# A change to a kernel

A Trainium2 kernel in Tile for eight cores. Each change is traced through the code before it is run; then its result is given, and at the end why.

## The inputs

From the reference program:

~~~python
kernel_name = 'mk_rec_standalone_d1_rec_r8_06926e'
_drawn_inputs = setup_float32
def setup_float32(seed: int=0):
    np.random.seed(seed)
    _w = jnp.asarray
    def _rec_inputs():
        import jax
        import jax.numpy as jnp
        _rk = jax.random.key(0)
        r_inputs = -0.000292821 + 1.00034 * jax.random.normal(jax.random.fold_in(_rk, 1), (1024, 32, 64), jnp.float32)
        return r_inputs
    r_inputs = _rec_inputs()
    def _L0_rec_setup():
        import jax, jax.numpy as jnp
        import numpy as np
        B, F_SIZE, DIM = (256, 32, 64)
        LAYER_SIZES = (128, 128)
        def _cin_forward(inputs, Ws, bs):
            batch, _, dim = inputs.shape
            x0 = inputs
            h = inputs
            finals = []
            n_layers = len(Ws)
            for i in range(n_layers):
                H = h.shape[1]
                M = x0.shape[1]
                z = jnp.einsum('bhd,bmd->bhmd', h, x0).reshape(batch, H * M, dim)
                out = jnp.einsum('bcd,oc->bod', z, Ws[i]) + bs[i][None, :, None]
                out = jax.nn.relu(out)
                size = Ws[i].shape[0]
                if i != n_layers - 1:
                    h = out[:, :size // 2, :]
                    finals.append(out[:, size // 2:, :])
                else:
                    finals.append(out)
            result = jnp.concatenate(finals, axis=1)
            return jnp.sum(result, axis=-1)
        key = jax.random.key(0)
        k1, k2, k3 = jax.random.split(key, 3)
        inputs = jax.random.normal(k1, (B, F_SIZE, DIM), dtype=jnp.float32)
        W0 = jax.random.normal(k2, (128, F_SIZE * F_SIZE), dtype=jnp.float32) * 0.03
        b0 = jnp.zeros((128,), dtype=jnp.float32)
        W1 = jax.random.normal(k3, (128, 64 * F_SIZE), dtype=jnp.float32) * 0.03
        b1 = jnp.zeros((128,), dtype=jnp.float32)
        return {'inputs': inputs, 'W0': W0, 'b0': b0, 'W1': W1, 'b1': b1}
    _L0_rec_all = _L0_rec_setup()
    _L0_rec_in = {k: v for k, v in _L0_rec_all.items() if k in ('W0', 'b0', 'W1', 'b1')}
    del _L0_rec_all
    return {'r_inputs': r_inputs, 'L0_rec_W0': _L0_rec_in['W0'], 'L0_rec_b0': _L0_rec_in['b0'], 'L0_rec_W1': _L0_rec_in['W1'], 'L0_rec_b1': _L0_rec_in['b1']}
def setup_float32(seed=0):
    import zlib
    import numpy as np
    out = dict(_drawn_inputs(seed))
    spreads = {'L0_rec_b0': (0.0, 0.1), 'L0_rec_b1': (0.0, 0.1)}
    factors = {}
    for name, (base, spread) in spreads.items():
        noise = np.random.default_rng([zlib.crc32(name.encode()), seed]).standard_normal(out[name].shape)
        drawn = base * np.exp(spread * noise) if base else spread * noise
        out[name] = jnp.asarray(drawn.astype(out[name].dtype))
    for name, factor in factors.items():
        out[name] = (out[name] * factor).astype(out[name].dtype)
    return out
def setup_inputs():
    return {k: jnp.asarray(v).astype(jnp.bfloat16) for k, v in setup_float32(0).items()}
~~~

## The kernel

This version passes the check below.

~~~python
from concourse import mybir
import concourse.bass as bass
BF = mybir.dt.bfloat16
F32 = mybir.dt.float32
AF = mybir.ActivationFunctionType
ALU = mybir.AluOpType
SG = 2048
NSG = 4
GROUPS = [(0, 512), (512, 512), (1024, 1024)] + [(1024 * k, 1024) for k in range(2, 7)] + [(7168, 512), (7680, 512)]
EARLY = 6144 // 64
def input_shard_spec():
    return {"r_inputs": (("core_a", "core_b", "hbm"), None, None)}
def kernel(tc, ins, outs):
    nc = tc.nc
    x, W0, b0, W1, b1 = (ins[k] for k in ("r_inputs", "L0_rec_W0", "L0_rec_b0", "L0_rec_W1", "L0_rec_b1"))
    out = outs[0]
    PS = bass.MemoryType.PSUM
    xd = nc.dram_tensor("xd", [48, 128, 64], BF)
    with (
        tc.tile_pool(name="const", bufs=1) as const,
        tc.tile_pool(name="xp", bufs=2) as xp,
        tc.tile_pool(name="ap", bufs=3) as apool,
        tc.tile_pool(name="zp", bufs=4) as zp,
        tc.tile_pool(name="ps", bufs=1, space=PS) as ps,
    ):
        def view(base, off, dims):
            return bass.AP(base.tensor, base.offset + off, [list(base.ap[0])] + [list(d) for d in dims])
        wh = const.tile([128, 48, 32], BF, name="wh")
        w1s = const.tile([128, 64, 32], BF, name="w1s")
        def stage(eng, lo, hi):
            return (lambda: eng.dma_start(out=xd[0:32, lo:hi, :], in_=x[lo:hi, :, :].rearrange("b m d -> m b d")),
                    lambda: eng.dma_start(out=xd[32:48, lo:hi, :], in_=x[lo:hi, 0:16, :].rearrange("b m d -> m b d")))
        stage(nc.sync, 0, 8)[0]()
        stage(nc.scalar, 0, 8)[1]()
        nc.sync.dma_start(out=wh[:, 0:32, :], in_=W0[:, :].rearrange("o (h m) -> o h m", m=32))
        for f in stage(nc.scalar, 8, 32):
            f()
        for f in stage(nc.gpsimd, 32, 64) + stage(nc.gpsimd, 64, 128):
            f()
        ones = const.tile([128, 128], BF, name="ones")
        ident = const.tile([128, 128], BF, name="ident")
        nc.vector.memset(ones[:], 1.0)
        nc.gpsimd.affine_select(out=ident[:], in_=ones[:], pattern=[[-1, 128]], base=0, channel_multiplier=1,
                                compare_op=ALU.is_equal, fill=0.0)
        flat = xd[:, :, :].rearrange("m b d -> m (b d)")
        def src(row, dims, n, col):
            return bass.AP(flat.tensor, flat.offset + row * 8192 + col, [[8192 * s, c] for s, c in dims] + [[1, n]])
        xt = {}
        def alloc_x(k):
            xt[k] = dict(S=xp.tile([128, 4, SG], BF, name="S"), U=xp.tile([128, SG], BF, name="U"),
                         D=xp.tile([128, 512], BF, name="D"), E=xp.tile([128, 512], BF, name="E"))
        def load_u(eng, k, lo, hi):
            for c in range(4):
                eng.dma_start(out=xt[k]["U"][32 * c:32 * c + 32, lo:hi], in_=src(0, [(1, 4), (4, 8)], hi - lo, SG * k + lo))
        def load_s(eng, k, lo, hi):
            for t in range(4):
                eng.dma_start(out=xt[k]["S"][:, t, lo:hi], in_=src(t, [(1, 16), (4, 8)], hi - lo, SG * k + lo))
        def load_de(eng, k):
            for name, row in (("D", 0), ("E", 16)):
                a = bass.AP(flat.tensor, flat.offset + row * 8192 + SG * k, [[512, 4], [8192, 32], [1, 512]])
                eng.dma_start(out=xt[k][name][:], in_=a)
        alloc_x(0)
        load_u(nc.scalar, 0, 0, 512)
        load_s(nc.sync, 0, 0, 512)
        load_de(nc.sync, 0)
        load_u(nc.sync, 0, 512, SG)
        load_s(nc.sync, 0, 512, SG)
        bias16 = const.tile([128, 2], BF, name="bias16")
        bias = const.tile([128, 2], F32, name="bias")
        nc.scalar.dma_start(out=bias16[:, 0:1], in_=b0[:].unsqueeze(1))
        nc.scalar.dma_start(out=bias16[:, 1:2], in_=b1[:].unsqueeze(1))
        nc.scalar.dma_start(out=w1s[:], in_=W1[:, :].rearrange("o (h m) -> o h m", m=32))
        alloc_x(1)
        load_u(nc.sync, 1, 0, SG)
        load_s(nc.sync, 1, 0, SG)
        load_de(nc.sync, 1)
        wm = const.tile([128, 32, 48], BF, name="wm")
        nc.vector.tensor_copy(wm[:, :, 0:32], wh[:, 0:32, :])
        nc.vector.tensor_copy(wm[:, :, 32:48], wh[:, 0:32, 0:16])
        nc.vector.tensor_copy(wh[:, 32:48, :], wh[:, 0:16, :])
        sp = const.tile([128, 4, 4, 32], BF, name="sp")
        whf = wh[:].rearrange("o h m -> o (h m)")
        wmf = wm[:].rearrange("o h m -> o (h m)")
        for t in range(4):
            nc.vector.tensor_tensor(sp[:, t].rearrange("o c (r a) -> o c r a", a=8), view(wmf, t, [[4, 4], [49, 4], [196, 8]]),
                                    view(whf, 32 * t, [[128, 4], [33, 4], [132, 8]]), op=ALU.add)
        nc.vector.tensor_scalar_mul(sp[:, 0, 0, :], sp[:, 0, 0, :], 0.5)
        spl = const.tile([128, 4, 32], BF, name="spl")
        nc.vector.tensor_copy(spl[:], view(wmf, 16, [[0, 4], [49, 32]]))
        nc.vector.tensor_copy(bias[:], bias16[:])
        l0 = const.tile([128, 5, 128], BF, name="l0")
        l1 = const.tile([128, 16, 128], BF, name="l1")
        wps = ps.tile([128, 512], F32, name="wps", tag="o10")
        for t in range(4):
            nc.tensor.matmul(wps[:, 128 * t:128 * t + 128], sp[:, t].rearrange("o c r -> o (c r)"), ident[:], start=True, stop=True)
        nc.scalar.copy(l0[:, 0:4, :], wps[:].rearrange("p (j o) -> p j o", o=128))
        wps2 = ps.tile([128, 128], F32, name="wps2", tag="o11")
        nc.tensor.matmul(wps2[:], spl[:].rearrange("o r s -> o (r s)"), ident[:], start=True, stop=True)
        nc.scalar.copy(l0[:, 4, :], wps2[:])
        w1d = const.tile([128, 64, 48], BF, name="w1d")
        nc.gpsimd.tensor_copy(w1d[:, :, 0:32], w1s[:])
        nc.gpsimd.tensor_copy(w1d[:, :, 32:48], w1s[:, :, 0:16])
        w1f = w1d[:].rearrange("o h m -> o (h m)")
        w1p = const.tile([128, 4, 4, 16, 8], BF, name="w1p")
        for i in range(4):
            nc.gpsimd.tensor_copy(w1p[:, i], view(w1f, 48 * i, [[1, 4], [193, 16], [4, 8]]))
            wq = ps.tile([128, 512], F32, name="wq", tag="o1%d" % i)
            for t in range(4):
                nc.tensor.matmul(wq[:, 128 * t:128 * t + 128], w1p[:, i, t].rearrange("o h m -> o (h m)"), ident[:], start=True, stop=True)
            nc.scalar.copy(l1[:, 4 * i:4 * i + 4, :], wq[:].rearrange("p (j o) -> p j o", o=128))
        s0 = const.tile([128, 128], F32, name="s0")
        s1 = const.tile([128, 128], F32, name="s1")
        def bcast(t, k):
            return t.unsqueeze(1).to_broadcast([128, k, t.shape[1]])
        acc0 = {}
        Aof = {}
        def left(k):
            zl = zp.tile([128, 512], BF, name="zl", tag="zl", bufs=2)
            nc.vector.tensor_mul(zl[:], xt[k]["D"][:], xt[k]["E"][:])
            acc0[k] = [ps.tile([128, 512], F32, name="o0%d" % r, tag="o0%d" % r) for r in range(4)]
            for r in range(4):
                nc.tensor.matmul(acc0[k][r][:], l0[32 * r:32 * r + 32, 4, :], zl[32 * r:32 * r + 32, :], start=True, stop=False)
        def layer0(g):
            c0, n = GROUPS[g]
            k, off = c0 // SG, c0 % SG
            S, U = xt[k]["S"], xt[k]["U"]
            o = acc0[k][off // 512:(off + n) // 512]
            z = zp.tile([128, 4, n], BF, name="z0", tag="z")
            for t in range(0, 4, 1024 // n):
                e = t + 1024 // n
                if e - t == 1:
                    nc.vector.tensor_mul(z[:, t, :], U[:, off:off + n], S[:, t, off:off + n])
                else:
                    nc.vector.tensor_mul(z[:, t:e, :], bcast(U[:, off:off + n], e - t), S[:, t:e, off:off + n])
            for t in range(4):
                for c in range(n // 512):
                    nc.tensor.matmul(o[c][:], l0[:, t, :], z[:, t, 512 * c:512 * c + 512], start=False, stop=(t == 3))
            hr = apool.tile([128, n], BF, name="hr", tag="hr")
            if g == 0:
                nc.vector.tensor_scalar(hr[0:64, :], o[0][0:64, :], bias[0:64, 0:1], 0.0, op0=ALU.add, op1=ALU.max)
                ho = apool.tile([128, n], BF, name="junk", tag="junk")
            else:
                ho = hr
            for j in range(n // 64):
                b = c0 // 64 + j
                nc.scalar.activation(ho[:, 64 * j:64 * j + 64], o[j // 8][:, 64 * (j % 8):64 * (j % 8) + 64], AF.Relu,
                                     bias=bias[:, 0:1], accum_out=s0[:, b:b + 1])
            A = []
            for i in range(4):
                a = apool.tile([128, n], BF, name="A%d" % i, tag="A%d" % i)
                nc.sync.dma_start(out=a[:], in_=hr[i:64:4, :].unsqueeze(1).to_broadcast([16, 8, n]))
                A.append(a)
            Aof[g] = A
        turn = [0]
        def layer1(g):
            c0, n = GROUPS[g]
            k, off = c0 // SG, c0 % SG
            S = xt[k]["S"]
            A = Aof.pop(g)
            nb = n // 512
            last = g == len(GROUPS) - 1
            o = []
            for c in range(nb):
                o.append(ps.tile([128, 512], F32, name="o1", tag="o1%d" % (turn[0] % 4)))
                turn[0] += 1
            junk = apool.tile([128, n], BF, name="junk", tag="junk")
            for i in range(4):
                z = zp.tile([128, 3, n], BF, name="z1", tag="z")
                zq = zp.tile([128, n], BF, name="zq", tag="zq", bufs=4)
                nc.gpsimd.tensor_mul(zq[:], A[i][:], S[:, 3, off:off + n])
                if g == 0:
                    for t in range(3):
                        nc.vector.tensor_mul(z[:, t, :], A[i][:], S[:, t, off:off + n])
                else:
                    nc.vector.tensor_mul(z[:], bcast(A[i][:], 3), S[:, 0:3, off:off + n])
                for t in range(4):
                    for c in range(nb):
                        rhs = (z[:, t, :] if t < 3 else zq[:])[:, 512 * c:512 * c + 512]
                        nc.tensor.matmul(o[c][:], l1[:, 4 * i + t, :], rhs, start=(i == 0 and t == 0), stop=(i == 3 and t == 3))
            nbat = n // 64
            na = nbat // 2 if last else nbat
            b = c0 // 64
            for j in range(na):
                nc.scalar.activation(junk[:, 64 * j:64 * j + 64], o[j // 8][:, 64 * (j % 8):64 * (j % 8) + 64], AF.Relu,
                                     bias=bias[:, 1:2], accum_out=s1[:, b + j:b + j + 1])
            if last:
                jf = const.tile([128, 4, 64], F32, name="jf")
                nc.vector.tensor_scalar(jf[:], o[0][:, 64 * na:512].rearrange("p (b d) -> p b d", d=64), bias[:, 1:2], 0.0,
                                        op0=ALU.add, op1=ALU.max)
                nc.vector.reduce_sum(s1[:, b + na:b + nbat], jf[:], axis=mybir.AxisListType.X)
        def ship(lo, hi):
            k = hi - lo
            s0b = const.tile([128, k], BF, name="s0b%d" % lo)
            s1b = const.tile([128, k], BF, name="s1b%d" % lo)
            fp = ps.tile([128, 192], F32, name="fp", tag="o00")
            mine = const.tile([k, 192], BF, name="mine%d" % lo)
            every = const.tile([k, 8, 192], BF, name="every%d" % lo)
            nc.vector.tensor_copy(s0b[64:128, :], s0[64:128, lo:hi])
            nc.tensor.matmul(fp[0:k, 0:64], s0b[64:128, :], ident[64:128, 64:128], start=True, stop=True)
            nc.vector.tensor_copy(s1b[:], s1[:, lo:hi])
            nc.tensor.matmul(fp[0:k, 64:192], s1b[:], ident[:], start=True, stop=True)
            nc.vector.tensor_copy(mine[:], fp[0:k, :])
            with tc.collective(replica_groups=[list(range(8))], shared_outs=[every[:]], sems=1) as cc:
                (recv,) = cc.sems
                cc.remote_dma_broadcast_einops(every[:], mine[:], remote_sem=recv, repeat="R p f -> S p R f")
                cc.wait_inc(recv, 16, acquire=[every[:]])
            nc.sync.dma_start(out=out.rearrange("(r p) f -> p r f", r=8)[lo:hi], in_=every[:])
        sgs = [[g for g, (c, n) in enumerate(GROUPS) if c // SG == k] for k in range(NSG)]
        def layer0_sg(k):
            left(k)
            for g in sgs[k]:
                layer0(g)
        layer0_sg(0)
        layer1(0)
        layer0_sg(1)
        for g in sgs[0][1:]:
            layer1(g)
        for k in range(1, NSG):
            if k + 1 < NSG:
                alloc_x(k + 1)
                load_u(nc.sync, k + 1, 0, SG)
                load_s(nc.sync, k + 1, 0, SG)
                load_de(nc.sync, k + 1)
                layer0_sg(k + 1)
            for g in sgs[k]:
                layer1(g)
            if k == 2:
                ship(0, EARLY)
        ship(EARLY, 128)
~~~

## The check

Each version is built for the chip and then run in the instruction-level simulator with its race detector on. The run must end, and the outputs must be finite and agree with the reference within bounds. A version can fail by a data race, a semaphore race, a deadlock, NaN or inf, wrong values, a read of memory that it has not written, or a refusal by the build. The simulator fills memory that was never written with NaN and refuses most reads of bytes that still belong to an earlier tile. Tile gives a tile its slot at its first write; tiles of one tag take their slots in the order in which the code first writes them, while other ready work may be reordered; a deadlock over slots is found when the kernel is built.

## Change 1, to the kernel above

~~~diff
--- before.py
+++ after.py
@@ -18,125 +18,127 @@
     xd = nc.dram_tensor("xd", [48, 128, 64], BF)
     with (
         tc.tile_pool(name="const", bufs=1) as const,
-        tc.tile_pool(name="xp", bufs=2) as xp,
+        tc.tile_pool(name="xp", bufs=3) as xp,
         tc.tile_pool(name="ap", bufs=3) as apool,
         tc.tile_pool(name="zp", bufs=4) as zp,
         tc.tile_pool(name="ps", bufs=1, space=PS) as ps,
     ):
         def view(base, off, dims):
             return bass.AP(base.tensor, base.offset + off, [list(base.ap[0])] + [list(d) for d in dims])
-        wh = const.tile([128, 48, 32], BF, name="wh")
-        w1s = const.tile([128, 64, 32], BF, name="w1s")
-        def stage(eng, lo, hi):
-            return (lambda: eng.dma_start(out=xd[0:32, lo:hi, :], in_=x[lo:hi, :, :].rearrange("b m d -> m b d")),
-                    lambda: eng.dma_start(out=xd[32:48, lo:hi, :], in_=x[lo:hi, 0:16, :].rearrange("b m d -> m b d")))
-        stage(nc.sync, 0, 8)[0]()
-        stage(nc.scalar, 0, 8)[1]()
-        nc.sync.dma_start(out=wh[:, 0:32, :], in_=W0[:, :].rearrange("o (h m) -> o h m", m=32))
-        for f in stage(nc.scalar, 8, 32):
-            f()
-        for f in stage(nc.gpsimd, 32, 64) + stage(nc.gpsimd, 64, 128):
-            f()
-        ones = const.tile([128, 128], BF, name="ones")
-        ident = const.tile([128, 128], BF, name="ident")
-        nc.vector.memset(ones[:], 1.0)
-        nc.gpsimd.affine_select(out=ident[:], in_=ones[:], pattern=[[-1, 128]], base=0, channel_multiplier=1,
-                                compare_op=ALU.is_equal, fill=0.0)
         flat = xd[:, :, :].rearrange("m b d -> m (b d)")
         def src(row, dims, n, col):
             return bass.AP(flat.tensor, flat.offset + row * 8192 + col, [[8192 * s, c] for s, c in dims] + [[1, n]])
         xt = {}
+        U = const.tile([128, 8192], BF, name="U")
         def alloc_x(k):
-            xt[k] = dict(S=xp.tile([128, 4, SG], BF, name="S"), U=xp.tile([128, SG], BF, name="U"),
-                         D=xp.tile([128, 512], BF, name="D"), E=xp.tile([128, 512], BF, name="E"))
-        def load_u(eng, k, lo, hi):
+            xt[k] = dict(S=xp.tile([128, 4, SG], BF, name="S"), D=xp.tile([128, 512], BF, name="D"),
+                         E=xp.tile([128, 512], BF, name="E"))
+        def stage_main(eng, lo, hi):
+            eng.dma_start(out=xd[0:32, lo:hi, :], in_=x[lo:hi, :, :].rearrange("b m d -> m b d"))
+        def stage_dup(eng, lo, hi):
+            eng.dma_start(out=xd[32:48, lo:hi, :], in_=x[lo:hi, 0:16, :].rearrange("b m d -> m b d"))
+        def load_u(eng, lo, hi):
             for c in range(4):
-                eng.dma_start(out=xt[k]["U"][32 * c:32 * c + 32, lo:hi], in_=src(0, [(1, 4), (4, 8)], hi - lo, SG * k + lo))
-        def load_s(eng, k, lo, hi):
-            for t in range(4):
-                eng.dma_start(out=xt[k]["S"][:, t, lo:hi], in_=src(t, [(1, 16), (4, 8)], hi - lo, SG * k + lo))
-        def load_de(eng, k):
+                eng.dma_start(out=U[32 * c:32 * c + 32, lo:hi], in_=src(0, [(1, 4), (4, 8)], hi - lo, lo))
+        def load_s(eng, lo, hi):
+            k = lo // SG
+            for t in range(4):
+                eng.dma_start(out=xt[k]["S"][:, t, lo - SG * k:hi - SG * k], in_=src(t, [(1, 16), (4, 8)], hi - lo, lo))
+        def load_de(eng, k, r0, r1):
             for name, row in (("D", 0), ("E", 16)):
-                a = bass.AP(flat.tensor, flat.offset + row * 8192 + SG * k, [[512, 4], [8192, 32], [1, 512]])
-                eng.dma_start(out=xt[k][name][:], in_=a)
-        alloc_x(0)
-        load_u(nc.scalar, 0, 0, 512)
-        load_s(nc.sync, 0, 0, 512)
-        load_de(nc.sync, 0)
-        load_u(nc.sync, 0, 512, SG)
-        load_s(nc.sync, 0, 512, SG)
+                a = bass.AP(flat.tensor, flat.offset + row * 8192 + SG * k + 512 * r0, [[512, r1 - r0], [8192, 32], [1, 512]])
+                eng.dma_start(out=xt[k][name][32 * r0:32 * r1, :], in_=a)
+        wh = const.tile([128, 48, 32], BF, name="wh")
+        w1s = const.tile([128, 64, 32], BF, name="w1s")
         bias16 = const.tile([128, 2], BF, name="bias16")
         bias = const.tile([128, 2], F32, name="bias")
-        nc.scalar.dma_start(out=bias16[:, 0:1], in_=b0[:].unsqueeze(1))
-        nc.scalar.dma_start(out=bias16[:, 1:2], in_=b1[:].unsqueeze(1))
-        nc.scalar.dma_start(out=w1s[:], in_=W1[:, :].rearrange("o (h m) -> o h m", m=32))
-        alloc_x(1)
-        load_u(nc.sync, 1, 0, SG)
-        load_s(nc.sync, 1, 0, SG)
-        load_de(nc.sync, 1)
-        wm = const.tile([128, 32, 48], BF, name="wm")
-        nc.vector.tensor_copy(wm[:, :, 0:32], wh[:, 0:32, :])
-        nc.vector.tensor_copy(wm[:, :, 32:48], wh[:, 0:32, 0:16])
-        nc.vector.tensor_copy(wh[:, 32:48, :], wh[:, 0:16, :])
-        sp = const.tile([128, 4, 4, 32], BF, name="sp")
-        whf = wh[:].rearrange("o h m -> o (h m)")
-        wmf = wm[:].rearrange("o h m -> o (h m)")
-        for t in range(4):
-            nc.vector.tensor_tensor(sp[:, t].rearrange("o c (r a) -> o c r a", a=8), view(wmf, t, [[4, 4], [49, 4], [196, 8]]),
-                                    view(whf, 32 * t, [[128, 4], [33, 4], [132, 8]]), op=ALU.add)
-        nc.vector.tensor_scalar_mul(sp[:, 0, 0, :], sp[:, 0, 0, :], 0.5)
-        spl = const.tile([128, 4, 32], BF, name="spl")
-        nc.vector.tensor_copy(spl[:], view(wmf, 16, [[0, 4], [49, 32]]))
-        nc.vector.tensor_copy(bias[:], bias16[:])
+        ones = const.tile([128, 128], BF, name="ones")
+        ident = const.tile([128, 128], BF, name="ident")
+        def prologue():
+            alloc_x(0)
+            stage_main(nc.sync, 0, 8)
+            stage_dup(nc.scalar, 0, 8)
+            nc.scalar.dma_start(out=wh[:, 0:32, :], in_=W0[:, :].rearrange("o (h m) -> o h m", m=32))
+            nc.vector.memset(ones[:], 1.0)
+            nc.gpsimd.affine_select(out=ident[:], in_=ones[:], pattern=[[-1, 128]], base=0, channel_multiplier=1,
+                                    compare_op=ALU.is_equal, fill=0.0)
+            nc.gpsimd.dma_start(out=bias16[:, 0:1], in_=b0[:].unsqueeze(1))
+            stage_main(nc.gpsimd, 8, 32)
+            stage_dup(nc.gpsimd, 8, 32)
+            nc.gpsimd.dma_start(out=w1s[:], in_=W1[:, :].rearrange("o (h m) -> o h m", m=32))
+            nc.gpsimd.dma_start(out=bias16[:, 1:2], in_=b1[:].unsqueeze(1))
+            stage_main(nc.gpsimd, 32, 64)
+            stage_dup(nc.gpsimd, 32, 64)
+            load_u(nc.scalar, 0, 512)
+            load_s(nc.sync, 0, 512)
+            load_de(nc.sync, 0, 0, 1)
         l0 = const.tile([128, 5, 128], BF, name="l0")
         l1 = const.tile([128, 16, 128], BF, name="l1")
-        wps = ps.tile([128, 512], F32, name="wps", tag="o10")
-        for t in range(4):
-            nc.tensor.matmul(wps[:, 128 * t:128 * t + 128], sp[:, t].rearrange("o c r -> o (c r)"), ident[:], start=True, stop=True)
-        nc.scalar.copy(l0[:, 0:4, :], wps[:].rearrange("p (j o) -> p j o", o=128))
-        wps2 = ps.tile([128, 128], F32, name="wps2", tag="o11")
-        nc.tensor.matmul(wps2[:], spl[:].rearrange("o r s -> o (r s)"), ident[:], start=True, stop=True)
-        nc.scalar.copy(l0[:, 4, :], wps2[:])
-        w1d = const.tile([128, 64, 48], BF, name="w1d")
-        nc.gpsimd.tensor_copy(w1d[:, :, 0:32], w1s[:])
-        nc.gpsimd.tensor_copy(w1d[:, :, 32:48], w1s[:, :, 0:16])
-        w1f = w1d[:].rearrange("o h m -> o (h m)")
-        w1p = const.tile([128, 4, 4, 16, 8], BF, name="w1p")
-        for i in range(4):
-            nc.gpsimd.tensor_copy(w1p[:, i], view(w1f, 48 * i, [[1, 4], [193, 16], [4, 8]]))
-            wq = ps.tile([128, 512], F32, name="wq", tag="o1%d" % i)
-            for t in range(4):
-                nc.tensor.matmul(wq[:, 128 * t:128 * t + 128], w1p[:, i, t].rearrange("o h m -> o (h m)"), ident[:], start=True, stop=True)
-            nc.scalar.copy(l1[:, 4 * i:4 * i + 4, :], wq[:].rearrange("p (j o) -> p j o", o=128))
+        def weights0():
+            wm = const.tile([128, 32, 48], BF, name="wm")
+            nc.vector.tensor_copy(wm[:, :, 0:32], wh[:, 0:32, :])
+            nc.vector.tensor_copy(wm[:, :, 32:48], wh[:, 0:32, 0:16])
+            nc.vector.tensor_copy(wh[:, 32:48, :], wh[:, 0:16, :])
+            sp = const.tile([128, 4, 4, 32], BF, name="sp")
+            whf = wh[:].rearrange("o h m -> o (h m)")
+            wmf = wm[:].rearrange("o h m -> o (h m)")
+            for t in range(4):
+                nc.vector.tensor_tensor(sp[:, t].rearrange("o c (r a) -> o c r a", a=8), view(wmf, t, [[4, 4], [49, 4], [196, 8]]),
+                                        view(whf, 32 * t, [[128, 4], [33, 4], [132, 8]]), op=ALU.add)
+            nc.vector.tensor_scalar_mul(sp[:, 0, 0, :], sp[:, 0, 0, :], 0.5)
+            spl = const.tile([128, 4, 32], BF, name="spl")
+            nc.vector.tensor_copy(spl[:], view(wmf, 16, [[0, 4], [49, 32]]))
+            wps = ps.tile([128, 512], F32, name="wps", tag="o10")
+            for t in range(4):
+                nc.tensor.matmul(wps[:, 128 * t:128 * t + 128], sp[:, t].rearrange("o c r -> o (c r)"), ident[:], start=True, stop=True)
+            nc.scalar.copy(l0[:, 0:4, :], wps[:].rearrange("p (j o) -> p j o", o=128))
+            wps2 = ps.tile([128, 128], F32, name="wps2", tag="o11")
+            nc.tensor.matmul(wps2[:], spl[:].rearrange("o r s -> o (r s)"), ident[:], start=True, stop=True)
+            nc.scalar.copy(l0[:, 4, :], wps2[:])
+        def weights1():
+            w1d = const.tile([128, 64, 48], BF, name="w1d")
+            nc.vector.tensor_copy(bias[:, 1:2], bias16[:, 1:2])
+            nc.vector.tensor_copy(w1d[:, :, 0:32], w1s[:])
+            nc.vector.tensor_copy(w1d[:, :, 32:48], w1s[:, :, 0:16])
+            w1f = w1d[:].rearrange("o h m -> o (h m)")
+            w1p = const.tile([128, 4, 4, 16, 8], BF, name="w1p")
+            for i in range(4):
+                nc.gpsimd.tensor_copy(w1p[:, i], view(w1f, 48 * i, [[1, 4], [193, 16], [4, 8]]))
+                wq = ps.tile([128, 512], F32, name="wq", tag="o1%d" % (i % 2 + 2))
+                for t in range(4):
+                    nc.tensor.matmul(wq[:, 128 * t:128 * t + 128], w1p[:, i, t].rearrange("o h m -> o (h m)"), ident[:], start=True, stop=True)
+                nc.scalar.copy(l1[:, 4 * i:4 * i + 4, :], wq[:].rearrange("p (j o) -> p j o", o=128))
         s0 = const.tile([128, 128], F32, name="s0")
         s1 = const.tile([128, 128], F32, name="s1")
         def bcast(t, k):
             return t.unsqueeze(1).to_broadcast([128, k, t.shape[1]])
         acc0 = {}
         Aof = {}
-        def left(k):
+        def left(k, r0=0, r1=4):
+            if r0 == 0:
+                acc0[k] = [ps.tile([128, 512], F32, name="o0%d" % r, tag="o0%d" % r) for r in range(4)]
             zl = zp.tile([128, 512], BF, name="zl", tag="zl", bufs=2)
-            nc.vector.tensor_mul(zl[:], xt[k]["D"][:], xt[k]["E"][:])
-            acc0[k] = [ps.tile([128, 512], F32, name="o0%d" % r, tag="o0%d" % r) for r in range(4)]
-            for r in range(4):
+            nc.vector.tensor_mul(zl[0:32 * r1, :], xt[k]["D"][0:32 * r1, :], xt[k]["E"][0:32 * r1, :])
+            for r in range(r0, r1):
                 nc.tensor.matmul(acc0[k][r][:], l0[32 * r:32 * r + 32, 4, :], zl[32 * r:32 * r + 32, :], start=True, stop=False)
         def layer0(g):
             c0, n = GROUPS[g]
             k, off = c0 // SG, c0 % SG
-            S, U = xt[k]["S"], xt[k]["U"]
+            S = xt[k]["S"]
             o = acc0[k][off // 512:(off + n) // 512]
             z = zp.tile([128, 4, n], BF, name="z0", tag="z")
             for t in range(0, 4, 1024 // n):
                 e = t + 1024 // n
                 if e - t == 1:
-                    nc.vector.tensor_mul(z[:, t, :], U[:, off:off + n], S[:, t, off:off + n])
+                    nc.vector.tensor_mul(z[:, t, :], U[:, c0:c0 + n], S[:, t, off:off + n])
                 else:
-                    nc.vector.tensor_mul(z[:, t:e, :], bcast(U[:, off:off + n], e - t), S[:, t:e, off:off + n])
+                    nc.vector.tensor_mul(z[:, t:e, :], bcast(U[:, c0:c0 + n], e - t), S[:, t:e, off:off + n])
             for t in range(4):
                 for c in range(n // 512):
                     nc.tensor.matmul(o[c][:], l0[:, t, :], z[:, t, 512 * c:512 * c + 512], start=False, stop=(t == 3))
             hr = apool.tile([128, n], BF, name="hr", tag="hr")
             if g == 0:
+                nc.vector.tensor_copy(bias[:, 0:1], bias16[:, 0:1])
                 nc.vector.tensor_scalar(hr[0:64, :], o[0][0:64, :], bias[0:64, 0:1], 0.0, op0=ALU.add, op1=ALU.max)
                 ho = apool.tile([128, n], BF, name="junk", tag="junk")
             else:
@@ -205,25 +207,53 @@
                 cc.remote_dma_broadcast_einops(every[:], mine[:], remote_sem=recv, repeat="R p f -> S p R f")
                 cc.wait_inc(recv, 16, acquire=[every[:]])
             nc.sync.dma_start(out=out.rearrange("(r p) f -> p r f", r=8)[lo:hi], in_=every[:])
-        sgs = [[g for g, (c, n) in enumerate(GROUPS) if c // SG == k] for k in range(NSG)]
-        def layer0_sg(k):
-            left(k)
-            for g in sgs[k]:
-                layer0(g)
-        layer0_sg(0)
-        layer1(0)
-        layer0_sg(1)
-        for g in sgs[0][1:]:
-            layer1(g)
-        for k in range(1, NSG):
-            if k + 1 < NSG:
-                alloc_x(k + 1)
-                load_u(nc.sync, k + 1, 0, SG)
-                load_s(nc.sync, k + 1, 0, SG)
-                load_de(nc.sync, k + 1)
-                layer0_sg(k + 1)
-            for g in sgs[k]:
-                layer1(g)
-            if k == 2:
-                ship(0, EARLY)
-        ship(EARLY, 128)
+        sched = tc.manual_schedule(engines={mybir.EngineType.PE, mybir.EngineType.DVE, mybir.EngineType.Activation,
+                                            mybir.EngineType.Pool, mybir.EngineType.SP})
+        with sched:
+            prologue()
+            weights0()
+            left(0, 0, 1)
+            load_u(nc.sync, 512, SG)
+            load_s(nc.sync, 512, 1024)
+            layer0(0)
+            load_de(nc.sync, 0, 1, 4)
+            left(0, 1, 4)
+            layer0(1)
+            load_s(nc.sync, 1024, SG)
+            weights1()
+            layer1(0)
+            alloc_x(1)
+            load_u(nc.sync, SG, 2 * SG)
+            load_s(nc.sync, SG, 2 * SG)
+            load_de(nc.sync, 1, 0, 4)
+            stage_main(nc.gpsimd, 64, 128)
+            stage_dup(nc.gpsimd, 64, 128)
+            layer0(2)
+            layer1(1)
+            left(1)
+            layer0(3)
+            alloc_x(2)
+            load_u(nc.sync, 2 * SG, 4 * SG)
+            load_s(nc.sync, 2 * SG, 3 * SG)
+            load_de(nc.sync, 2, 0, 4)
+            layer0(4)
+            layer1(2)
+            left(2)
+            layer0(5)
+            layer1(3)
+            layer0(6)
+            alloc_x(3)
+            load_s(nc.sync, 3 * SG, 4 * SG)
+            load_de(nc.sync, 3, 0, 4)
+            layer1(4)
+            left(3)
+            layer0(7)
+            layer1(5)
+            layer0(8)
+            layer1(6)
+            layer0(9)
+            layer1(7)
+            ship(0, EARLY)
+            layer1(8)
+            layer1(9)
+            ship(EARLY, 128)
~~~

### Trace

1. The diff, in order.
- `xp` goes from `bufs=2` to 3. `U` leaves `xp` and becomes one const tile `[128, 8192]`.
- `stage` is split into `stage_main` and `stage_dup`; `load_u` and `load_s` take global columns; `load_de` takes a row-block range.
- Loads move into `prologue()`. W0 goes to the scalar queue, and W1, b0, b1 and stages 8..64 to gpsimd.
- `weights0()` and `weights1()` wrap the weight building. `w1d` copies move to vector, `wq` tags become `o12`/`o13`, and `bias` is copied one column at a time.
- `left(k, r0, r1)` can work on part of the blocks; `layer0` indexes `U` by `c0`.
- The driver becomes a fixed order under `tc.manual_schedule` over five engines, with `ship` inside.

2. Space. `xp` was 2·(16384+4096+1024+1024) = 45056 B and is now 3·18432 = 55296 B. `U` adds 16384 B to const.
- Const without `U` is about 37200 B: `w1d` 6144, two `every` 6144, `l1`, `w1s` and `w1p` 4096 each, `wh` and `wm` 3072 each, and the rest.
- `ap` is 3·6·2048 = 36864 B. `zp` is 4·8192 + 2·1024 + 4·2048 = 43008 B.
- The sum is near 188800 B. The Trainium skill's SBUF page gives about 208 KiB usable (212992 B). It fits with over 20 KiB left.

3. Staging against loads. Is each `xd` column written before a load of it in program order?
- Batches 0..8 (columns 0..512) come from sync and scalar at the start, rows 0..31 and 32..47. `load_u(nc.scalar, 0, 512)`, `load_s(nc.sync, 0, 512)` and `load_de(nc.sync, 0, 0, 1)` follow. The last reads row 16+31 = 47 at most and columns 0..511.
- Batches 8..32 (512..2047) and 32..64 (2048..4095) are staged on gpsimd in `prologue`. Loads of 512..2047 and of `SG..2*SG` come later.
- Batches 64..128 are staged after `load_de(nc.sync, 1, 0, 4)`, before `load_u(nc.sync, 2 * SG, 4 * SG)`.
- Issue order alone does not order a load after its stage. The accesses are visible reads and writes of `xd`, so a semaphore is generated for each RAW pair. No load precedes its stage.

4. `load_de` addresses. For `r0=1, r1=4, k=0` the source starts at column 512 with counts 3, 32, 512; the destination is partitions 32..127, 96·512 elements, which matches. For `r0=0, r1=1` it is 1·32·512 into partitions 0..31. Partition 32r+m gets row m in `D` and row 16+m in `E`, columns 512r onward, as `left` expects.

5. `left` in parts. `left(0, 0, 1)` multiplies only `zl[0:32, :]`, whose `D` and `E` rows were loaded, and its matmul reads `zl[0:32, :]`. `left(0, 1, 4)` takes a new `zl` and multiplies rows 0..127 after `load_de(nc.sync, 0, 1, 4)`. No unwritten row is read. `acc0[0]` is made only at `r0 == 0`, so the second call writes `o01`..`o03` of the same four tiles. Each bank gets `start=True` once, before its `layer0` matmuls with `start=False`.

6. Does a 32-row matmul beside a full-height one endanger a bank? `left` puts blocks r in four different banks. The later accumulation into a bank is a 128-row matmul that shares the row group, in TensorE order. The disjoint row tiles of `left` never meet in one bank.

7. `S` and `U` coverage. `layer0(0)` reads columns 0..511. `layer0(1)` reads 512..1023, loaded by `load_u(nc.sync, 512, SG)` and `load_s(nc.sync, 512, 1024)`. `layer0(2)` reads 1024..2047 after `load_s(nc.sync, 1024, SG)`. `layer0(3)` and `(4)` use k=1, `(5)` and `(6)` k=2, `(7)`..`(9)` k=3, each after its loads. In `load_s`, `k = lo // SG` with `hi` at most `SG*(k+1)` stays inside one tile. Closed by `S"][:, t, lo - SG * k:hi - SG * k]`.

8. Slots under a fixed order. A slot wait whose releasing reader sits later in the same engine's order would be a cycle.
- `xp`: k=3 takes k=0's slot. The last reader of `S` 0 is `layer1(2)`, and `alloc_x(3)`'s loads come after `layer1(3)`. Clear.
- `A0`..`A3`, `bufs=3`: after `layer0(4)` the live groups are 2, 3, 4. Then 3,4,5; 4,5,6; 5,6,7; 6,7,8; 7,8,9. Never four, as each `layer1(g)` comes before the fourth set.
- `hr` dies with its four DMAs and `junk` with its activations. `z` (four) and `zq` (four) are consumed by matmuls in the same iteration.
- `o00`..`o03`: `left(1)` follows `layer0(2)`, `left(2)` follows `layer0(4)`, `left(3)` follows `layer0(6)`. The `fp` in tag `o00` follows `layer0(9)`.

9. PSUM in the weights. `wps` holds `o10`, `wps2` `o11`, and `wq` goes `o12, o13, o12, o13`. The third `wq` waits for the first scalar copy, which precedes the third's matmuls in program order. `layer1(0)` takes `o10` with `turn[0]` 0, `layer1(1)` `o11`, `layer1(2)` `o12`/`o13`; each earlier user is evacuated. Eight tags fill eight banks, as 8·2 KiB allows.

10. `bias` in pieces. Column 0 is copied in `layer0` at `g == 0`, just before the `tensor_scalar` that reads it, and the activations follow. Column 1 is copied in `weights1()`, before `layer1(0)`. Both `bias16` columns have gpsimd DMAs in `prologue`. On VectorE the copy then pointer-scalar read is exactly the stale case the Trainium skill's VectorE page warns of without a semaphore; here the dependency is an ordinary tracked RAW on `bias`, so a wait is put in.

11. Engine legality of moved work. `w1d` copies on vector are SBUF to SBUF and `w1p` copies on gpsimd touch no PSUM. Gpsimd DMAs are plain copies without transpose. `view(w1f, 48*i, ...)` reaches 144+3+2895+28 = 3070, inside 3072.

12. In-order queues: can the SP order block itself? SP holds `load_u(nc.sync, 512, SG)` (waits on gpsimd staging), then group 0's A copies (wait on DVE), then `load_de(nc.sync, 0, 1, 4)`. DVE needs that last load only at `left(0, 1, 4)`, after group 0's `hr`. Every wait points backwards in one sequential program, so no cycle arises.

13. `ship(0, EARLY)` needs batches 0..95, columns below 6144, groups 0..6. `layer1(6)` and `layer0(6)` precede it. A wait for peers there delays later work but nothing a peer needs before sending its own `mine`, as all eight cores run the same order. `ship(EARLY, 128)` follows `layer1(9)`. How the builder treats `tc.collective` inside `tc.manual_schedule` is not shown, so nothing is concluded from it.

14. Weighing. No unwritten read, slot cycle, bank clash or space excess follows from the printed lines. The riskiest new access is the partial `zl` path of `left(0, 0, 1)`, closed by `zl[0:32 * r1, :]` with a matmul over the same 32 rows. The next is slot order under the manual schedule, closed by at most three live A sets. The forecast is a pass, with residual risk in the scheduling call around the collectives.

Verdict before the run: it passes the check (chance of passing: 83 in 100).

### Result

The version passed the check.

## Why change 1 passed

A near version read memory that it had not written, or went out of bounds:

~~~text
concourse.bass_interp.WorkerFailure: Worker process crashed during simulation: 1 (exit code 1), 2 (exit code 1), 3 (exit code 1), 4 (exit code 1), 5 (exit code 1), 6 (exit code 1), 7 (exit code 1), 8 (exit code 1)
Worker 1 raised RuntimeError: Attempt to read data for sbuf tensor bias_113 (id: 10) accessed memory that's uninitialized
(The other workers' errors are in this exception's `raised`, and on stderr.)
~~~

From that version to this one:

~~~diff
--- before.py
+++ after.py
@@ -98,4 +98,5 @@
         def weights1():
             w1d = const.tile([128, 64, 48], BF, name="w1d")
+            nc.vector.tensor_copy(bias[:, 1:2], bias16[:, 1:2])
             nc.vector.tensor_copy(w1d[:, :, 0:32], w1s[:])
             nc.vector.tensor_copy(w1d[:, :, 32:48], w1s[:, :, 0:16])
@@ -138,4 +139,5 @@
             hr = apool.tile([128, n], BF, name="hr", tag="hr")
             if g == 0:
+                nc.vector.tensor_copy(bias[:, 0:1], bias16[:, 0:1])
                 nc.vector.tensor_scalar(hr[0:64, :], o[0][0:64, :], bias[0:64, 0:1], 0.0, op0=ALU.add, op1=ALU.max)
                 ho = apool.tile([128, n], BF, name="junk", tag="junk")
@@ -215,5 +217,4 @@
             load_s(nc.sync, 512, 1024)
             layer0(0)
-            nc.vector.tensor_copy(bias[:], bias16[:])
             load_de(nc.sync, 0, 1, 4)
             left(0, 1, 4)
~~~

The easiest place to break was `bias`. Change 1 removes the early `nc.vector.tensor_copy(bias[:], bias16[:])`, which in the starting kernel stood in the weight setup ahead of every `layer0` call.

The near version put that copy after `layer0(0)`. Inside `layer0`, at `g == 0`, the `tensor_scalar` takes `bias[0:64, 0:1]` and the activations take `bias[:, 0:1]`. Both were therefore traced before any write to `bias`. A dependency is built from a write traced before its read, so none could protect them. The message names `bias_113` as uninitialized, but not the reading instruction; the likely reader is that `tensor_scalar`.

In the version that passed, `nc.vector.tensor_copy(bias[:, 0:1], bias16[:, 0:1])` stands directly before it. Column 1 is copied in `weights1()`, which the driver calls before `layer1(0)`, the first reader of `bias[:, 1:2]`. Both `bias16` columns are loaded in `prologue()`.

The deciding rule, that bytes must be written before they are read, comes from the stated check and the message. The code supplies the order.

On a chip. No chip run of this version is shown, and a pass in the simulator leaves that open.

The trace in hindsight. Step 10 decided it: it places both column copies ahead of their readers, which is what the near version lacked.

Step 10 overstates with "exactly the stale case": the VectorE page's measured scalar case has `tensor_reduce` as producer, not a copy.

Step 13's "A wait for peers there delays later work" does not hold for `cc.wait_inc` and `layer1(8)` and `layer1(9)`. By default `cc.wait_inc` holds no engine. Accesses to `every` wait for it, here the output DMA on SP, and `layer1(8)` and `layer1(9)` issue nothing on SP.

Step 13 left the collective inside `tc.manual_schedule` open, and step 10 assumed the wait is inserted there. The pass settles both for the checker only.

To carry over. When a setup copy is moved or split in a kernel whose driver order is rewritten, find the first reader of each column, helper functions included, and check that its write is traced before that call.
